# A change to a kernel

A Trainium2 kernel in raw Bass. Each change is traced through the code before it is run; then its result is given, and at the end why.

## The inputs

From the reference program:

~~~python
kernel_name = 'mk_perceiver_d2_seqx_r4_9baca3'
~~~

The reference program's inputs, by name, type and shape:

~~~text
x: float32 [1, 128, 256]
ctx_1024: float32 [1, 12544, 256]
mask_BxSxS2_bf1: bool [1, 128, 12544]
L0_xattn_Wq: float32 [256, 256]
L0_xattn_Wkv: float32 [256, 512]
L0_xattn_Wo: float32 [256, 256]
L0_attn_Wq: float32 [256, 768]
L0_attn_Wk: float32 [256, 768]
L0_attn_Wv: float32 [256, 1536]
L0_attn_Wg: float32 [256, 1536]
L0_attn_Wo: float32 [1536, 256]
L0_attn_conv_q: float32 [768, 4]
L0_attn_conv_k: float32 [768, 4]
L0_attn_conv_v: float32 [1536, 4]
L0_attn_Wgk: float32 [256, 12]
L0_attn_Wb: float32 [256, 12]
L0_attn_b_b: float32 [12]
L0_attn_A_log: float32 [12]
L0_attn_dt_bias: float32 [12]
L0_attn_g_norm_weight: float32 [128]
L0_ffn_router_w: float32 [8, 256]
L0_ffn_router_b: float32 [8]
L0_ffn_expert_w: float32 [8, 256, 256]
L0_ffn_expert_b: float32 [8, 256]
L1_xattn_Wq: float32 [256, 256]
L1_xattn_bq: float32 [256]
L1_xattn_Wk: float32 [256, 256]
L1_xattn_bk: float32 [256]
L1_xattn_Wv: float32 [256, 256]
L1_xattn_bv: float32 [256]
L1_attn_Wqkv: float32 [768, 256]
L1_attn_Wout: float32 [256, 256]
L1_attn_Wgate: float32 [256, 256]
L1_attn_bgate: float32 [256]
L1_attn_decay_param: float32 [16]
L1_ffn_Wg: float32 [256, 8]
L1_ffn_bg: float32 [8]
L1_ffn_We: float32 [8, 256, 256]
L1_ffn_be: float32 [8, 256]
~~~

## The kernel

This version passes the check below. Parts that the changes do not touch are left out, as marked.

~~~python
from contextlib import ExitStack
import concourse.bass as bass
from concourse import mybir
F32 = mybir.dt.float32
BF16 = mybir.dt.bfloat16
U8 = mybir.dt.uint8
ALU = mybir.AluOpType
ACT = mybir.ActivationFunctionType
AX = mybir.AxisListType
P = 128
D = 256
DC = D // P
M = 12544
# ... lines 14 to 40 left out
GH = 4
# ... lines 42 to 44 left out
E = 8
HL, DL = 16, 16
def build(nc, a, out):
# ... lines 48 to 50 left out
    def S(name):
        if name not in sems:
            sems[name] = nc.alloc_semaphore(name)
        return sems[name]
# ... lines 55 to 64 left out
    def nth(name):
        counts[name] = counts.get(name, 0) + 1
        return counts[name]
    def bc(ap, axis, shape):
        return ap.unsqueeze(axis).to_broadcast(shape)
    def wcols(w, c=DC):
        return w.rearrange("(c p) n -> p c n", c=c)
    def sb(st, name, shape, dt=F32):
        return st.enter_context(nc.sbuf_tensor(name, shape, dt))
    def running_maximum(dve, x, c, s, mx, top, run, reads, steps):
        dve.wait_ge(S("smread" + x), reads * (c + 1))
        dve.tensor_reduce(top[:], mx[:], AX.X, ALU.max).then_inc(S("maxstep" + x), 1)
        dve.wait_ge(S("maxstep" + x), steps * c + 1)
        dve.tensor_tensor(run[:, s], run[:, 1 - s], top[:], ALU.max).then_inc(S("maxstep" + x), 1)
        dve.wait_ge(S("maxstep" + x), steps * c + 2)
    with ctx:
        psum = ctx.enter_context(nc.psum_tensor("bank", [P, 8, 512], F32))
        bank = [psum[:, i, :] for i in range(8)]
        bankb = [b.bitcast(BF16) for b in bank]
        keep = ctx.enter_context(ExitStack())
        xres = sb(keep, "xres", [P, D])
        ident = sb(keep, "ident", [P, P])
# ... lines 87 to 93 left out
        stats = sb(keep, "stats", [P, 6])
        mv = sb(keep, "mv", [P, 2])
        rstd = sb(keep, "rstd", [P, 1])
        xn = sb(keep, "xn", [P, D])
        hT = sb(keep, "hT", [P, DC, P])
        def ln_dve(dve, tag):
            dve.bn_stats(stats[:], xres[:]).then_inc(S(tag + "_stats"), 1)
            dve.wait_ge(S(tag + "_stats"), nth(tag + "_stats"))
            dve.bn_aggr(mv[:], stats[:]).then_inc(S(tag + "_var"), 1)
            dve.wait_ge(S(tag + "_var"), nth(tag + "_var"))
            dve.wait_ge(S(tag + "_rstd"), 2)
            dve.tensor_scalar(xn[:], xres[:], mv[:, 0:1], rstd[:, 0:1], ALU.subtract, ALU.mult).then_inc(S(tag + "_xn"), 1)
            dve.wait_ge(S(tag + "_xn"), nth(tag + "_xn"))
        def ln_pool(pool, tag):
            pool.wait_ge(S(tag + "_var"), 1)
            pool.tensor_scalar(rstd[:], mv[:, 1:2], LN_EPS, None, ALU.add).then_inc(S(tag + "_rstd"), 1)
            pool.wait_ge(S(tag + "_rstd"), nth(tag + "_rstd"))
            pool.tensor_tensor(rstd[:], rstd[:], mhalf[:, 0:1], ALU.pow).then_inc(S(tag + "_rstd"), 1)
# ... lines 112 to 117 left out
        def spin(pe, b, n):
            for _ in range(n):
                pe.matmul(bank[b][:, 0:P], ident[:], ident[:], start=True, stop=True)
        def ln_act(act, tag, b):
            act.wait_ge(S(tag + "_xnT"), 1)
            act.copy(hT[:].rearrange("p k t -> p (k t)"), bank[b][:, 0:D]).then_inc(S(tag + "_hT"), 1)
# ... lines 124 to 146 left out
        def load_later_weights(eng, part):
            def get(dst, src):
                eng.dma_start(dst, src).then_inc(S("gw_in"), 16)
# ... lines 150 to 227 left out
        def load_quarters(eng, tile, m, name):
            rows = m.rearrange("(i t) d -> t i d", t=SQ)
            for j in range(P // SQ):
                eng.dma_start(tile[j * SQ:(j + 1) * SQ], rows[:, :, j * QC:(j + 1) * QC]).then_inc(S(name), 16)
# ... lines 232 to 261 left out
        def first_sync(sp):
            sp.dma_start(xres[:], a["x"].rearrange("b q d -> (b q) d")).then_inc(S("x_in"), 16)
# ... lines 264 to 266 left out
        def first_gpsimd(pool):
            pool.memset(mhalf[:], -0.5).then_inc(S("mhalf"), 1)
            pool.wait_ge(S("mhalf"), 1)
            pool.memset(ident[:], 0.0).then_inc(S("ident"), 1)
            pool.wait_ge(S("ident"), nth("ident"))
            pool.affine_select(out=ident[:], in_=ident[:], compare_op=ALU.not_equal, fill=1.0, base=0,
                                          pattern=[[-1, P]], channel_multiplier=1).then_inc(S("ident"), 1)
            pool.wait_ge(S("ident"), nth("ident"))
# ... lines 275 to 289 left out
        def first_tensor(pe):
            pe.wait_ge(S("ident"), 2)
# ... lines 292 to 317 left out
        with nc.Block() as block:
            @block.gpsimd
            def _(pool):
                first_gpsimd(pool)
                pool.tensor_copy(identb[:], ident[:]).then_inc(S("identb"), 1)
# ... lines 323 to 355 left out
                def parts(c, k):
# ... lines 357 to 364 left out
                    pool.tensor_tensor(kh[:, 1, b], f, kh[:, 0, b], ALU.subtract).then_inc(S("k21"), 1)
                    pool.wait_ge(S("k21"), 4 * c + k + 1)
                    pool.tensor_tensor(f, f, kh[:, 0, b], ALU.subtract).then_inc(S("kr1"), 1)
                    pool.wait_ge(S("kr1"), 4 * c + k + 1)
                    pool.tensor_tensor(kh[:, 2, b], f, kh[:, 1, b], ALU.subtract).then_inc(S("k31"), 1)
# ... lines 370 to 420 left out
            def _(pe):
# ... lines 422 to 510 left out
                def step(c, s, n, plan=PE0):
# ... lines 512 to 532 left out
            def _(dve):
                first_vector(dve)
                def side(op, c, s, n):
# ... lines 536 to 562 left out
                    elif op[0] == "M":
# ... lines 564 to 569 left out
                        dve.tensor_tensor(dm0[:, s], run0[:, 1 - s], run0[:, s], ALU.subtract).then_inc(S("dm0"), 1)
                def rescale(c, s):
                    dve.wait_ge(S("acc0"), 4 * c + 1)
                    dve.wait_ge(S("f0"), c + 1)
                    dve.tensor_tensor(acc0[:], acc0[:], bc(f0[:, s, :], 2, [P, H0, D0 + 1]), ALU.mult).then_inc(S("acc0"), 1)
                    for half in range(2):
                        dve.wait_ge(S("acc0"), 4 * c + 2 + half)
                        dve.tensor_tensor(acc0[:, :, D0], acc0[:, :, D0], den0[:, s, :, half],
                                          ALU.add).then_inc(S("acc0"), 1)
                    dve.wait_ge(S("ob0"), c + 1)
                    dve.tensor_tensor(acc0[:, :, 0:D0], acc0[:, :, 0:D0],
                                      bank[OB][:, 0:D].rearrange("p (h d) -> p h d", h=H0),
                                      ALU.add).then_inc(S("acc0"), 1)
                def penalty(c, s, n):
# ... lines 584 to 586 left out
                    dve.tensor_scalar(pen0[:], mask0[:, s], MASKED, -MASKED, ALU.mult,
                                      ALU.add).then_inc(S("pen0"), 1)
# ... lines 589 to 607 left out
                def step(c, s, n):
# ... lines 609 to 619 left out
                def last(c, s, n):
# ... lines 621 to 628 left out
            def _(act):
                first_scalar(act)
                def side(op, c, s, n):
# ... lines 632 to 639 left out
                    elif op[0] == "W":
                        act.wait_ge(S("WT1_psum"), 1)
                        act.copy(WTq[:].rearrange("p k o -> p (k o)"), bank[OB]).then_inc(S("WT1"), 1)
# ... lines 643 to 670 left out
                    elif op[0] == "F":
                        act.wait_ge(S("dm0"), c + 1)
                        act.activation(f0[:, s, :], dm0[:, s, :], ACT.Exp).then_inc(S("f0"), 1)
                def exps(c, s, half, h):
# ... lines 675 to 678 left out
                def take_exps(t):
                    act.wait_ge(S("pt0"), t + 1)
                    act.wait_ge(S("pv0"), CT * (NCH - 1))
                    act.copy(pT0[:, t].rearrange("p h q -> p (h q)"), bank[SX[t % 4]][:]).then_inc(S("pTa0"), 1)
                def read_out(c):
                    act.wait_ge(S("pv0"), CT * (c + 1))
                    act.wait_ge(S("acc0"), 4 * c + 1)
                    act.copy(ots0[:], bank[OT][:, 0:H0 // 2 * P]).then_inc(S("ots0"), 1)
                for op in ACT0[1:5] + ("W0",) + ACT0[5:]:
                    side(op, 0, 0, 0)
                def step(c, s, n):
# ... lines 690 to 697 left out
                def last(c, s, n):
# ... lines 699 to 748 left out
        def b4(i):
            return bank[i][:].rearrange("p (h t) -> p h t", h=GH)
# ... lines 751 to 755 left out
        with nc.Block() as block:
# ... lines 757 to 764 left out
            def _(pool):
# ... lines 766 to 770 left out
                def add_taps(g):
# ... lines 772 to 774 left out
                    pool.tensor_tensor(c, t[3], t[2], ALU.add).then_inc(S("tapsum"), 1)
                    pool.wait_ge(S("tapsum"), nth("tapsum"))
                    pool.tensor_tensor(c, c, t[1], ALU.add).then_inc(S("tapsum"), 1)
                    pool.wait_ge(S("tapsum"), nth("tapsum"))
                    pool.tensor_tensor(c, c, t[0], ALU.add).then_inc(S("convp"), 1)
# ... lines 780 to 786 left out
                pool.tensor_tensor(DT[:], Ec[:], bc(tri[:], 1, [P, NH, P]), ALU.mult).then_inc(S("DT"), 1)
# ... lines 788 to 792 left out
                pool.tensor_tensor(sg[:], sg[:], bc(gnw[:], 1, [P, NH, DV]), ALU.mult).then_inc(S("sgw"), 1)
# ... lines 794 to 797 left out
            def _(dve):
# ... lines 799 to 802 left out
                dve.reciprocal(rd0[:], rd0[:]).then_inc(S("o0step"), 1)
# ... lines 804 to 807 left out
                dve.tensor_tensor(o3, acc0[:, :, 0:D0], bc(rd0[:], 2, [P, H0, D0]), ALU.mult).then_inc(S("o0"), 1)
                dve.wait_ge(S("o0"), nth("o0"))
                dve.wait_ge(S("x1_psum"), 1)
                dve.tensor_tensor(xres[:], xres[:], bank[6][:, 0:D], ALU.add).then_inc(S("x1"), 1)
# ... lines 812 to 814 left out
                dve.tensor_tensor(gz[:], bank[7][:, 0:2 * NH], gbias[:], ALU.add).then_inc(S("gstep"), 1)
# ... lines 816 to 825 left out
                dve.tensor_scalar(ge[:], ge[:], 1.0, None, ALU.add).then_inc(S("ge1"), 1)
                dve.wait_ge(S("ge1"), nth("ge1"))
                dve.reciprocal(beta[:], ge[:, NH:]).then_inc(S("beta"), 1)
                dve.wait_ge(S("beta"), nth("beta"))
                dve.wait_ge(S("softplus"), 1)
                dve.tensor_tensor(gp[:], gp[:], ge[:, 0:NH], ALU.add).then_inc(S("gstep"), 1)
# ... lines 832 to 835 left out
                dve.tensor_tensor(R[:], bc(tri[:], 1, [P, NH, P]), bc(gk[:], 2, [P, NH, P]), ALU.mult).then_inc(S("R"), 1)
# ... lines 837 to 852 left out
                dve.tensor_scalar(nk[:], bank[ZB[0]][:, 0:NH], 1e-6, None, ALU.add).then_inc(S("nk"), 1)
                dve.wait_ge(S("nk"), 1)
                dve.reciprocal(ck[:], nk[:]).then_inc(S("ck"), 1)
                dve.wait_ge(S("ck"), 1)
                dve.tensor_tensor(ck[:], ck[:], beta[:], ALU.mult).then_inc(S("ck"), 1)
                for g in range(NG):
# ... lines 859 to 862 left out
                    dve.tensor_tensor(U[:, hb(g)], AT[:, hb(g)], bc(level[:, 0], 1, [P, GH, P]), ALU.mult).then_inc(S("Ustep"), 1)
                    dve.wait_ge(S("Ustep"), g + 1)
                    dve.tensor_tensor(U[:, hb(g)], U[:, hb(g)], bc(ident[:], 1, [P, GH, P]), ALU.add).then_inc(S("U1"), 1)
                    dve.wait_ge(S("U1"), g + 1)
                    dve.transpose(X[:, hb(g)], U[:, hb(g)]).then_inc(S("X1"), 1)
                def values_rows(g):
                    dve.wait_ge(S("vT"), g + 1)
                    dve.tensor_tensor(vt[:, hb(g)], b4(SIDE[g]), bc(rk[:, hb(g)], 2, [P, GH, P]), ALU.mult).then_inc(S("vt"), 1)
# ... lines 871 to 873 left out
                for n in range(1, NL + 1):
                    for g in range(NG):
# ... lines 876 to 879 left out
                        dve.tensor_tensor(Z[:, hb(g)], b4(ZB[g]), bc(level[:, n], 1, [P, GH, P]), ALU.mult).then_inc(S("Z"), 1)
                    if n == NL:
                        query_rows(2)
                    for g in range(NG):
                        dve.wait_ge(S("XZ"), NG * (n - 1) + g + 1)
                        if n < NL:
                            if n == 1:
                                dve.wait_ge(S("X1"), g + 1)
                            dve.tensor_tensor(X[:, hb(g)], X[:, hb(g)], b4(XB[g]), ALU.subtract).then_inc(S("X"), 1)
                        else:
                            dve.wait_ge(S("U"), NG * (NL - 2) + g + 1)
                            dve.tensor_tensor(U[:, hb(g)], U[:, hb(g)], b4(XB[g]), ALU.subtract).then_inc(S("U5"), 1)
                    if n == 3:
                        dve.wait_ge(S("n2q"), 1)
                        dve.tensor_scalar(tq[:], bank[SIDE[0]][:, 0:NH], 1e-6, DV * LN_EPS * DK, ALU.add, ALU.mult).then_inc(S("tq"), 1)
# ... lines 895 to 901 left out
                for g in range(NG):
                    dve.wait_ge(S("dmm"), g + 1)
                    dve.wait_ge(S("w"), g + 1)
                    dve.tensor_tensor(w[HALF:, hb(g)], w[HALF:, hb(g)], b4(ZB[g])[HALF:], ALU.subtract).then_inc(S("dl"), 1)
                dve.wait_ge(S("sgw"), 1)
                dve.wait_ge(S("tq"), 1)
                def normalised(g):
                    dve.wait_ge(S("og"), g + 1)
                    dve.wait_ge(S("rms"), g + 1)
                    dve.tensor_tensor(oh[:, hb(g)], oh[:, hb(g)], bc(ss[:, hb(g)], 2, [P, GH, DV]), ALU.mult).then_inc(S("on"), 1)
                for g in range(NG):
                    dve.wait_ge(S("osq"), g + 1)
                    dve.tensor_reduce(ss[:, hb(g)], Z[:, hb(g)], AX.X, ALU.add).then_inc(S("ss"), 1)
                    dve.wait_ge(S("ss"), 2 * g + 1)
                    dve.tensor_tensor(ss[:, hb(g)], ss[:, hb(g)], tq[:, hb(g)], ALU.add).then_inc(S("ss"), 1)
                    dve.tensor_tensor(oh[:, hb(g)], b4(XB[g]), sg[:, hb(g)], ALU.mult).then_inc(S("og"), 1)
# ... lines 918 to 921 left out
                dve.tensor_tensor(xres[:], xres[:], bank[SIDE[0]][:, 0:D], ALU.add).then_inc(S("x2"), 1)
                dve.wait_ge(S("x2"), nth("x2"))
            @block.scalar
            def _(act):
# ... lines 926 to 933 left out
                def keep_rows(g):
                    b0, n = GROUPS[g]
                    act.wait_ge(S("cproj"), g + 1)
                    act.copy(xpad[:, b0:b0 + n, TAPS - 1:], b4(GBANK[g])[:, 0:n]).then_inc(S("qcopy"), 1)
# ... lines 938 to 952 left out
                def gate(g):
                    act.wait_ge(S("gproj"), g + 1)
                    act.activation(sg[:, hb(g)], b4(SIDE[g]), ACT.Silu).then_inc(S("sg"), 1)
# ... lines 956 to 966 left out
                act.copy(oT0[:].rearrange("p k t -> p (k t)"), bank[7][:, 0:D]).then_inc(S("o0T"), 1)
# ... lines 968 to 971 left out
                act.activation(nA[:], nA[:], ACT.Exp).then_inc(S("nA"), 1)
                act.wait_ge(S("ge_in"), 1)
                act.activation(ge[:], ge[:], ACT.Exp).then_inc(S("ge"), 1)
# ... lines 975 to 986 left out
                for g in range(NG):
                    act.wait_ge(S("dsum"), g + 1)
                    act.activation(Ek[:, hb(g)], b4(DB[g]), ACT.Exp).then_inc(S("Ek"), 1)
# ... lines 990 to 1020 left out
                for g in range(NG):
                    act.wait_ge(S("wmm"), g + 1)
                    act.copy(w[:, hb(g)], b4(XB[g])).then_inc(S("w"), 1)
                for g in range(NG):
                    act.wait_ge(S("zmm"), g + 1)
                    act.copy(Z[HALF:, hb(g)], b4(ZB[g])[HALF:]).then_inc(S("z"), 1)
                for g in range(NG):
                    act.wait_ge(S("omm"), g + 1)
                    act.activation(Z[:, hb(g)], b4(XB[g]), ACT.Square).then_inc(S("osq"), 1)
                def expert(i):
                    act.wait_ge(S("e0T_psum"), i + 1)
                    act.copy(eT0[:, :, i, :], bank[EBANK[i]][:].rearrange("p (k o) -> p k o", k=DC)).then_inc(S("e0T"), 1)
                for i in range(4):
                    expert(i)
                for g in range(NG):
                    act.wait_ge(S("oT_psum"), g + 1)
                    act.copy(oT[:, hb(g)], b4(ZB[g])).then_inc(S("oT"), 1)
# ... lines 1038 to 1043 left out
            def _(pe):
                def heads(g, b, lhs, rhs, name, transpose=False):
                    for j in range(GH):
                        h = g * GH + j
                        o = bank[b][:, j * P:(j + 1) * P]
                        ins = pe.transpose(o, lhs(h), ident[:]) if transpose else \
                            pe.matmul(o, lhs(h), rhs(h), start=True, stop=True)
                    ins.then_inc(S(name), 1)
                def project(g):
                    b0, n = GROUPS[g]
                    for j in range(n):
                        b = b0 + j
                        for k in range(DC):
                            ins = pe.matmul(bank[GBANK[g]][:, j * P:(j + 1) * P], Wc[:, k, b * P:(b + 1) * P], hT[:, k, :],
                                            start=(k == 0), stop=(k == DC - 1))
                    ins.then_inc(S("cproj"), 1)
                def gate(g):
                    for k in range(DC):
                        ins = pe.matmul(bank[SIDE[g]][:], hT[:, k, :], Wg[:, k, g * 512:(g + 1) * 512],
# ... lines 1063 to 1091 left out
                spin(pe, 4, 2)
                pe.wait_ge(S("o0"), 1)
                for k in range(DC):
                    ins = pe.transpose(bank[7][:, k * P:(k + 1) * P], o0[:, k * P:(k + 1) * P], ident[:])
# ... lines 1096 to 1104 left out
                spin(pe, 3, 2)
                pe.wait_ge(S("ln1_hT"), 1)
                pe.wait_ge(S("gw_in"), 16 * GW_LOADS)
                for k in range(DC):
                    ins = pe.matmul(bank[7][:, 0:2 * NH], hT[:, k, :], Wgb[:, k, :], start=(k == 0), stop=(k == DC - 1))
# ... lines 1110 to 1122 left out
                spin(pe, 2, 5)
# ... lines 1124 to 1132 left out
                for n in range(1, NL + 1):
                    for g in range(NG):
# ... lines 1135 to 1144 left out
                        heads(g, ZB[g], lambda h: AT[:, h], lambda h: X[:, h], "Zmm")
# ... lines 1146 to 1152 left out
                    for g in range(NG):
# ... lines 1154 to 1156 left out
                        if n < NL:
                            heads(g, XB[g], lambda h: U[:, h], lambda h: Z[:, h], "XZ")
                        else:
                            heads(g, XB[g], lambda h: Z[:, h], lambda h: U[:, h], "XZ")
# ... lines 1161 to 1171 left out
                for g in range(NG):
# ... lines 1173 to 1177 left out
                    heads(g, SIDE[g], lambda h: cv[:, 2 * KB + h], None, "vT", True)
                for g in range(NG):
                    pe.wait_ge(S("U5"), g + 1)
                    pe.wait_ge(S("vt"), g + 1)
                    heads(g, XB[g], lambda h: U[:, h], lambda h: vt[:, h], "wmm")
# ... lines 1183 to 1196 left out
                for g in range(NG):
                    pe.wait_ge(S("dl"), g + 1)
                    heads(g, XB[g], lambda h: at[:, h], lambda h: w[:, h], "omm")
                def expert(i):
                    if i in (2, 3, 7):
                        pe.wait_ge(S("e0T"), EFREED[i])
                    if EBANK[i] in XB and i < 7:
                        pe.wait_ge(S("og"), XB.index(EBANK[i]) + 1)
                    for k in range(DC):
                        for c in range(DC):
                            ins = pe.transpose(bank[EBANK[i]][:, (k * DC + c) * P:(k * DC + c + 1) * P],
                                               ew[:, i * DC + c, k * P:(k + 1) * P], ident[:])
                    ins.then_inc(S("e0T_psum"), 1)
                pe.wait_ge(S("ew0_in"), 16)
                for i in range(4):
                    expert(i)
                for g in range(NG):
                    pe.wait_ge(S("on"), g + 1)
                    heads(g, ZB[g], lambda h: oh[:, h], None, "oT_psum", True)
                    if g == 0:
                        expert(4)
                        expert(5)
                    if g:
                        into_rows(g - 1)
                into_rows(NG - 1)
                expert(6)
                expert(7)
# ... lines 1224 to 1230 stand in the diff
            rw = sb(mo, "rw" + tag, [E, D])
            rb = sb(mo, "rb" + tag, [P, E])
            eb = sb(mo, "eb" + tag, [E, D])
            order = sb(mo, "order" + tag, [P, E])
            lg = sb(mo, "lg" + tag, [P, E])
            lx = sb(mo, "lx" + tag, [P, E])
            best = sb(mo, "best" + tag, [P, 1])
            pick = sb(mo, "pick" + tag, [P, E])
            eq = sb(mo, "eq" + tag, [P, E])
            chosen = sb(mo, "chosen" + tag, [P, E])
# ... lines 1241 to 1246 stand in the diff
                if last:
                    pe.wait_ge(S(n("eT")), 2 * g + 2)
# ... lines 1249 to 1254 stand in the diff
                if router_rows:
                    sp.dma_start(rw[:], router).then_inc(S(n("rw_in")), 16)
                else:
                    sp.dma_start(rwT[:], wcols(router)).then_inc(S(n("rw_in")), 16)
                sp.dma_start(rb[:], router_bias.partition_broadcast(P)).then_inc(S(n("rb_in")), 16)
                sp.dma_start(eb[:], expert_bias).then_inc(S(n("eb_in")), 16)
                if loads:
                    loads(sp)
                if last:
                    sp.wait_ge(S(n("x")), 1)
                    sp.dma_start(out.rearrange("b q d -> (b q) d"), xres[:]).then_inc(S("out"), 16)
                    sp.wait_ge(S("out"), 16)
            def mixture_gpsimd(pool):
                for e in range(E):
                    pool.memset(order[:, e:e + 1], float(E - e)).then_inc(S(n("order")), 1)
                ln_pool(pool, n("ln"))
                if clears:
                    clears(pool)
            def mixture_tensor(pe):
                if last:
                    pe.wait_ge(S(n("eT")), 5)
                spin(pe, 3 if last else 7, 6 if last else 3)
                ln_pe(pe, n("ln"), 0)
                spin(pe, 3 if last else 7, 2)
                pe.wait_ge(S(n("rw_in")), 16)
                if router_rows:
                    for k in range(DC):
                        ins = pe.transpose(bank[1][:, k * E:(k + 1) * E], rw[:, k * P:(k + 1) * P], ident[0:E, 0:E])
                    ins.then_inc(S(n("rwT_psum")), 1)
                    pe.wait_ge(S(n("rwT")), 1)
                pe.wait_ge(S(n("ln_hT")), 1)
                if last:
                    pe.wait_ge(S(n("eT")), E)
# ... lines 1288 to 1300 stand in the diff
                    act.copy(rwT[:].rearrange("p k e -> p (k e)"), bank[1][:, 0:DC * E]).then_inc(S(n("rwT")), 1)
                ln_act(act, n("ln"), 0)
                act.wait_ge(S(n("shifted")), 1)
                act.activation(ex[:], lx[:], ACT.Exp).then_inc(S(n("ex")), 1)
# ... lines 1305 to 1314 stand in the diff
                dve.tensor_scalar(lx[:], lg[:], best[:, 0:1], None, ALU.subtract).then_inc(S(n("shifted")), 1)
                dve.wait_ge(S(n("shifted")), nth(n("shifted")))
                dve.wait_ge(S(n("order")), E)
                for r in range(top):
                    if r:
                        dve.scalar_tensor_tensor(out=lg[:], in0=pick[:], scalar=LOWEST, in1=lg[:], op0=ALU.mult,
                                                     op1=ALU.add).then_inc(S(n("step")), 1)
                        dve.wait_ge(S(n("step")), nth(n("step")))
                        dve.tensor_reduce(best[:], lg[:], AX.X, ALU.max).then_inc(S(n("step")), 1)
                        dve.wait_ge(S(n("step")), nth(n("step")))
                    dve.tensor_scalar(eq[:], lg[:], best[:, 0:1], None, ALU.is_ge).then_inc(S(n("step")), 1)
                    dve.wait_ge(S(n("step")), nth(n("step")))
                    dve.tensor_tensor(eq[:], eq[:], order[:], ALU.mult).then_inc(S(n("step")), 1)
                    dve.wait_ge(S(n("step")), nth(n("step")))
                    dve.tensor_reduce(best[:], eq[:], AX.X, ALU.max).then_inc(S(n("step")), 1)
                    dve.wait_ge(S(n("step")), nth(n("step")))
                    dve.tensor_scalar(pick[:], eq[:], best[:, 0:1], None, ALU.is_ge).then_inc(S(n("step")), 1)
                    dve.wait_ge(S(n("step")), nth(n("step")))
                    if r:
                        dve.tensor_tensor(chosen[:], chosen[:], pick[:], ALU.add).then_inc(S(n("step")), 1)
                        dve.wait_ge(S(n("step")), nth(n("step")))
                    else:
                        dve.tensor_copy(chosen[:], pick[:]).then_inc(S(n("step")), 1)
                        dve.wait_ge(S(n("step")), nth(n("step")))
                dve.wait_ge(S(n("ex")), 1)
                dve.tensor_tensor(wt[:], ex[:], chosen[:], ALU.mult).then_inc(S(n("step")), 1)
                dve.wait_ge(S(n("step")), nth(n("step")))
                dve.tensor_reduce(total[:], ex[:] if top == 1 else wt[:], AX.X, ALU.add).then_inc(S(n("step")), 1)
                dve.wait_ge(S(n("step")), nth(n("step")))
# ... lines 1344 to 1358 stand in the diff
        QAT = DC * 10 * P
        OAT = QAT + H1 * P
        lT = home[:, 0:QAT].rearrange("p (k b o) -> p k b o", k=DC, b=10)
        qrows = home[0:KONES, QAT:OAT].bitcast(BF16).rearrange("r (s h q) -> r s h q", s=2, h=H1)
        ots1 = home[:, OAT:OAT + GH * P]
        o1 = home[:, OAT + GH * P:OAT + GH * P + D]
        blk16 = home[:, OAT + GH * P + D:OAT + GH * P + D + P]
        qf = home[:, OAT + GH * P + D + P:OAT + GH * P + 2 * D + P].rearrange("p (b q) -> p b q", b=DC)
        q3 = home[:, OAT + GH * P + 2 * D + P:OAT + GH * P + 2 * D + P + 3 * DC * P // 2].bitcast(BF16).rearrange(
            "p (t b q) -> p t b q", t=3, b=DC)
        dec = sb(lw, "dec", [P, DC])
        bg = sb(lw, "bg", [P, DC])
        xb = ExitStack()
        acc1 = sb(xb, "acc1", [P, H1, D1 + 1])
        bv1 = sb(xb, "bv1", [P, D])
        rd1 = sb(xb, "rd1", [P, H1])
        l1 = ExitStack()
        R1, PR = 3, 8
        krows = [sb(l1, f"krows{half}", [KONES, R1, H1, HW[half]], BF16) for half in range(2)]
        v1 = sb(l1, "v1", [P, R1, CT, VW])
# ... lines 1379 to 1390 left out
        GPARTS = 4
        def gather(sp, c, half):
            for part in range(GPARTS):
                heads = slice(part * H1 // GPARTS, (part + 1) * H1 // GPARTS)
                sp.dma_start(krows[half][0:KROWS, c % R1, heads].rearrange("r h m -> r (h m)"),
                             kscr[half][c].rearrange("j (d h) b m -> (j d) (h b) m", d=D1)[:, heads].rearrange("r h m -> r (h m)")
# ... lines 1397 to 1401 left out
        def l1_loads(sp):
# ... lines 1403 to 1406 left out
            for c in range(DC):
                sp.dma_start(dec[:, c:c + 1], dp[c].unsqueeze(1).to_broadcast([HL // DC, DL]).unsqueeze(2)
# ... lines 1409 to 1433 left out
        moe0 = experts("moe0", a["L0_ffn_router_w"], True, a["L0_ffn_router_b"], a["L0_ffn_expert_b"], 1, False,
# ... lines 1435 to 1469 left out
        def second_sync(sp):
# ... lines 1471 to 1475 left out
            def late_weights(sp, part):
                if part == 0:
# ... lines 1478 to 1514 left out
        def second_gpsimd(pool):
            def maximum(c):
# ... lines 1517 to 1523 left out
                pool.tensor_tensor(neg1[:], neg1[:], n31[:, 0, 0:H1], ALU.subtract).then_inc(S("maxstep1"), 1)
# ... lines 1525 to 1527 left out
                pool.tensor_tensor(n31[:, 2, 0:H1], neg1[:], n31[:, 1, 0:H1], ALU.subtract).then_inc(S("n31"), 1)
                if some(c - 1):
                    pool.wait_ge(S("f1"), c - 1)
                pool.tensor_tensor(dm1[:, s], run1[:, 1 - s], run1[:, s], ALU.subtract).then_inc(S("dm1"), 1)
            def rescale(c):
                pool.wait_ge(S("acc1"), 2 * c + 1)
                pool.wait_ge(S("f1"), c + 1)
                pool.tensor_tensor(acc1[:], acc1[:], bc(f1[:, c % 2, :], 2, [P, H1, D1 + 1]), ALU.mult).then_inc(S("acc1"), 1)
            def block_mask():
                pool.memset(blk16[:], 1.0).then_inc(S("blk16"), 1)
                pool.wait_ge(S("blk16"), nth("blk16"))
                v = blk16[:].rearrange("p (b u) -> p b u", u=DL)
                pool.affine_select(out=v, in_=v, compare_op=ALU.is_ge, fill=0.0, base=0,
                                              pattern=[[-DL, P // DL], [0, DL]], channel_multiplier=1).then_inc(S("blk16"), 1)
                pool.wait_ge(S("blk16"), nth("blk16"))
                pool.affine_select(out=v, in_=v, compare_op=ALU.is_ge, fill=0.0, base=DL - 1,
                                              pattern=[[DL, P // DL], [0, DL]], channel_multiplier=-1).then_inc(S("blk16"), 1)
# ... lines 1545 to 1561 left out
        def second_tensor(pe):
# ... lines 1563 to 1636 left out
            for b in range(DC):
                for i in range(DC):
                    ins = pe.matmul(bank[5][:, b * P:(b + 1) * P], WTq[:, i, b * P:(b + 1) * P],
                                    hT[:, i, :], start=(i == 0), stop=(i == DC - 1))
            ins.then_inc(S("q1_psum"), 1)
            pe.wait_ge(S("lraw_in"), 48)
            for i, b in enumerate(LB):
                for k in range(DC):
                    for c in range(2):
                        ins = pe.transpose(bank[b][:, (k * 2 + c) * P:(k * 2 + c + 1) * P],
                                           lraw[:, 2 * i + c, k * P:(k + 1) * P], ident[:])
# ... lines 1648 to 1659 left out
            def pick_rows(i):
                pe.wait_ge(S("lT"), (0, 0, 1, 2)[i])
# ... lines 1662 to 1670 left out
            pe.wait_ge(S("lT"), len(LB))
            for n, op in enumerate(PRO1):
# ... lines 1673 to 1682 left out
                elif n > len(PRO1) - 5:
                    spin(pe, 6, 2)
# ... lines 1685 to 1702 left out
        def second_vector(dve):
            def query():
                dve.wait_ge(S("q1_psum"), 1)
                for b in range(DC):
                    dve.tensor_scalar(qf[:, b], bank[5][:, b * P:(b + 1) * P], b1[:, 0, b:b + 1], S1,
                                                ALU.add, ALU.mult).then_inc(S("qf"), 1)
# ... lines 1709 to 1711 left out
                dve.tensor_tensor(qf[:], qf[:], q3[:, 0], ALU.subtract).then_inc(S("qf"), 1)
# ... lines 1713 to 1715 left out
                dve.tensor_tensor(q3[:, 2], qf[:], q3[:, 1], ALU.subtract).then_inc(S("q3"), 1)
# ... lines 1717 to 1734 left out
            def add_values(c):
                dve.wait_ge(S("acc1"), 2 * c + 2)
                dve.wait_ge(S("ob1"), c + 1)
                dve.tensor_tensor(acc1[:], acc1[:],
                                  bank[sm_bank(("R", c, 0))].rearrange("p (h d) -> p h d", h=H1)[:, :, 0:D1 + 1],
                                  ALU.add).then_inc(S("acc1"), 1)
# ... lines 1741 to 1747 left out
            ln_dve(dve, "ln2")
            dve.wait_ge(S("bv1_in"), 16)
            dve.tensor_tensor(xres[:], xres[:], bv1[:], ALU.add).then_inc(S("x3"), 1)
# ... lines 1751 to 1763 left out
        def second_scalar(act):
            def rows_of_maximum(c):
                act.wait_ge(S("mt1"), c + 1)
                act.copy(n3T1[:, c % 2, :], bankb[sm_bank(("M", c, 0))][0:3 * HP, 0:P]).then_inc(S("n3T1"), 1)
                act.wait_ge(S("dm1"), c + 1)
                act.activation(f1[:, c % 2, :], dm1[:, c % 2, :], ACT.Exp).then_inc(S("f1"), 1)
            def softmax(c, u):
# ... lines 1771 to 1774 left out
                act.activation(p1[:, g % PR, :], bank[ST1[g % 3]][:], ACT.Exp).then_inc(S("exp1"), 1)
            ln_act(act, "ln2", 4)
            for i, b in enumerate(LB):
                act.wait_ge(S("lT_psum"), i + 1)
                act.copy(lT[:, :, 2 * i:2 * i + 2, :], bank[b][:].rearrange("p (k c o) -> p k c o", k=DC, c=2)
                         ).then_inc(S("lT"), 1)
            for i in range(NPICK):
                act.wait_ge(S("qpick_psum"), i + 1)
                act.copy(qrows[0:KROWS, 0].rearrange("r (b l) q -> r l b q", b=DC)[:, 2 * i:2 * i + 2],
                         bank[PBANK[i]][0:KROWS].rearrange("r (l b q) -> r l b q", l=2, b=DC)).then_inc(S("qpicked"), 1)
            def take_late(i):
# ... lines 1786 to 1788 left out
                act.copy(v1late[:, i, 0:H1 * (D1 + 1)].rearrange("p (h d) -> p h d", h=H1)[:, :, 0:D1],
# ... lines 1790 to 1793 left out
            act.activation(dec[:], dec[:], ACT.Exp, scale=-1.0).then_inc(S("edec"), 1)
# ... lines 1795 to 1798 left out
                softmax(0, u)
            for c in range(NCH):
                for t in range(CT):
                    for k in range(SLOTS):
                        if k < 2:
                            for u in (4 * t + 2 * k + 4, 4 * t + 2 * k + 5):
                                if u < UNITS:
                                    softmax(c, u)
                                elif c + 1 < NCH:
                                    softmax(c + 1, u - UNITS)
                        for kind, d, h in plan1(c, t, k):
                            if kind == "M":
                                rows_of_maximum(d)
        moe0[0].close()
        l1.close()
        la = ExitStack()
        eT1 = sb(la, "eT1", [P, DC, E, D])
        qkv = sb(la, "qkv", [P, 6, P])
        ng = sb(la, "ng", [P, 4, P])
# ... lines 1818 to 1830 stand in the diff
            dve.wait_ge(S("lstep"), nth("lstep"))
            o3 = o1[:].rearrange("p (h d) -> p h d", h=H1)
            dve.tensor_tensor(o3, acc1[:, :, 0:D1], bc(rd1[:], 2, [P, H1, D1]), ALU.mult).then_inc(S("lstep"), 1)
            dve.wait_ge(S("lstep"), nth("lstep"))
            dve.tensor_tensor(xres[:], xres[:], o1[:], ALU.add).then_inc(S("lstep"), 1)
            dve.wait_ge(S("lstep"), nth("lstep"))
            ln_dve(dve, "ln3")
            dve.wait_ge(S("edec"), 1)
            dve.tensor_scalar(dec[:], dec[:], 1.0, None, ALU.add).then_inc(S("decstep"), 1)
            dve.wait_ge(S("decstep"), nth("decstep"))
            dve.reciprocal(dec[:], dec[:]).then_inc(S("decstep"), 1)
# ... lines 1842 to 1892 stand in the diff
            expert(2)
            act.wait_ge(S("gate_psum"), 1)
            for c in range(DC):
                act.activation(gl[:, c], bank[6][:, c * P:(c + 1) * P], ACT.Sigmoid,
                               bias=bg[:, c:c + 1]).then_inc(S("gate"), 1)
# ... lines 1898 to 1903 stand in the diff
                for k in range(DC):
                    for c in range(DC):
# ... lines 1906 to 1947 stand in the diff
                moe0[1](sp)
                second_sync(sp)
                sp.wait_ge(S("ln3_xn"), 1)
                moe1[1](sp)
            @block.gpsimd
            def _(pool):
                moe0[2](pool)
                second_gpsimd(pool)
                linear_gpsimd(pool)
                moe1[2](pool)
            @block.tensor
            def _(pe):
                moe0[3](pe)
                second_tensor(pe)
                linear_tensor(pe)
                moe1[3](pe)
            @block.scalar
            def _(act):
                moe0[4](act)
                second_scalar(act)
                linear_scalar(act)
                moe1[4](act)
            @block.vector
            def _(dve):
# ... lines 1972 to 1974 left out
                moe1[5](dve)
        moe1[0].close()
        la.close()
# ... lines 1978 to 1996 left out
~~~

## The check

Each version is built for the chip and then run in the instruction-level simulator with its race detector on. The run must end, and the outputs must be finite and agree with the reference within bounds. A version can fail by a data race, a semaphore race, a deadlock, NaN or inf, wrong values, a read of memory that it has not written, or a refusal by the build. The simulator fills memory that was never written with NaN and refuses most reads of bytes that still belong to an earlier tile.

## Change 1, to the kernel above

~~~diff
--- before.py
+++ after.py
@@ -1224,7 +1224,7 @@
         gd.close()
         xa.close()
         gw.close()
-        def experts(tag, router, router_rows, router_bias, expert_bias, top, last, loads=None, clears=None, turned=None):
+        def experts(tag, router, router_rows, router_bias, expert_bias, top, last, loads=None, clears=None, turned=None, x=xres):
             mo = ExitStack()
             eT = turned
             rwT = sb(mo, "rwT" + tag, [P, DC, E])
@@ -1241,6 +1241,7 @@
             ex = sb(mo, "ex" + tag, [P, E])
             total = sb(mo, "total" + tag, [P, 1])
             wt = sb(mo, "wt" + tag, [P, E])
+            wr = sb(mo, "wr" + tag, [P, E])
             wtT = rw[:, 0:P]
             n = lambda name: tag + name
             def product(pe, g):
@@ -1249,6 +1250,11 @@
                 b = (5, 6, 7, 0)[g]
                 for k in range(DC):
                     ins = pe.matmul(bank[b][:], hT[:, k, :], eT[:, k, 2 * g:2 * g + 2].rearrange("p e o -> p (e o)"),
+                                    start=(k == 0), stop=(k == DC - 1))
+                ins.then_inc(S(n("y")), 1)
+            def single_product(pe, e):
+                for k in range(DC):
+                    ins = pe.matmul(bank[0][:, e % 2 * D:(e % 2 + 1) * D], hT[:, k, :], eT[:, k, e, :],
                                     start=(k == 0), stop=(k == DC - 1))
                 ins.then_inc(S(n("y")), 1)
             def mixture_sync(sp):
@@ -1288,13 +1294,15 @@
                 for k in range(DC):
                     ins = pe.matmul(bank[2][:, 0:E], hT[:, k, :], rwT[:, k, :], start=(k == 0), stop=(k == DC - 1))
                 ins.then_inc(S(n("logits_psum")), 1)
-                for g in range(E // 2):
+                for g in range(E // 2 - 1):
                     product(pe, g)
                 pe.wait_ge(S(n("wt")), 1)
                 pe.transpose(bank[1][0:E, 0:P], wt[:], ident[:]).then_inc(S(n("wtT_psum")), 1)
+                single_product(pe, E - 2)
                 pe.wait_ge(S(n("wtT")), 1)
                 pe.wait_ge(S(n("eb_in")), 16)
                 pe.matmul(bank[2][:, 0:D], wtT[:], eb[:], start=True, stop=True).then_inc(S(n("bias_psum")), 1)
+                single_product(pe, E - 1)
             def mixture_scalar(act):
                 if router_rows:
                     act.wait_ge(S(n("rwT_psum")), 1)
@@ -1305,10 +1313,18 @@
                 act.wait_ge(S(n("wtT_psum")), 1)
                 act.copy(wtT[:], bank[1][0:E, 0:P]).then_inc(S(n("wtT")), 1)
             def mixture_vector(dve):
-                ln_dve(dve, n("ln"))
+                dve.bn_stats(stats[:], x[:]).then_inc(S(n("ln_stats")), 1)
+                dve.wait_ge(S(n("ln_stats")), 1)
+                dve.bn_aggr(mv[:], stats[:]).then_inc(S(n("ln_var")), 1)
+                dve.wait_ge(S(n("ln_var")), 1)
+                dve.tensor_scalar(xn[:], x[:], mv[:, 0:1], None, ALU.subtract).then_inc(S(n("ln_xn")), 1)
+                if x is not xres:
+                    dve.tensor_copy(xres[:], x[:]).then_inc(S(n("x_copy")), 1)
                 dve.wait_ge(S(n("rb_in")), 16)
+                dve.wait_ge(S(n("ln_rstd")), 2)
                 dve.wait_ge(S(n("logits_psum")), 1)
-                dve.tensor_tensor(lg[:], bank[2][:, 0:E], rb[:], ALU.add).then_inc(S(n("step")), 1)
+                dve.scalar_tensor_tensor(out=lg[:], in0=bank[2][:, 0:E], scalar=rstd[:, 0:1], in1=rb[:], op0=ALU.mult,
+                                         op1=ALU.add).then_inc(S(n("step")), 1)
                 dve.wait_ge(S(n("step")), nth(n("step")))
                 dve.tensor_reduce(best[:], lg[:], AX.X, ALU.max).then_inc(S(n("step")), 1)
                 dve.wait_ge(S(n("step")), nth(n("step")))
@@ -1344,15 +1360,23 @@
                 dve.reciprocal(total[:], total[:]).then_inc(S(n("step")), 1)
                 dve.wait_ge(S(n("step")), nth(n("step")))
                 dve.tensor_scalar(wt[:], wt[:], total[:, 0:1], None, ALU.mult).then_inc(S(n("wt")), 1)
-                dve.wait_ge(S(n("wt")), nth(n("wt")))
+                dve.wait_ge(S(n("wt")), 1)
+                dve.tensor_scalar(wr[:], wt[:], rstd[:, 0:1], None, ALU.mult).then_inc(S(n("wr")), 1)
+                dve.wait_ge(S(n("wr")), 1)
+                if x is not xres:
+                    dve.wait_ge(S(n("x_copy")), 1)
                 for e in range(E):
-                    dve.wait_ge(S(n("y")), e // 2 + 1)
+                    if e == E - 1:
+                        dve.wait_ge(S(n("bias_psum")), 1)
+                        dve.tensor_tensor(xres[:], xres[:], bank[2][:, 0:D], ALU.add).then_inc(S(n("step")), 1)
+                        dve.wait_ge(S(n("step")), nth(n("step")))
+                    dve.wait_ge(S(n("y")), e // 2 + 1 + e // (E - 1))
                     dve.scalar_tensor_tensor(out=xres[:], in0=bank[(5, 6, 7, 0)[e // 2]][:, (e % 2) * D:(e % 2 + 1) * D],
-                                                 scalar=wt[:, e:e + 1], in1=xres[:], op0=ALU.mult, op1=ALU.add).then_inc(S(n("step")), 1)
-                    dve.wait_ge(S(n("step")), nth(n("step")))
-                dve.wait_ge(S(n("bias_psum")), 1)
-                dve.tensor_tensor(xres[:], xres[:], bank[2][:, 0:D], ALU.add).then_inc(S(n("x")), 1)
-                dve.wait_ge(S(n("x")), nth(n("x")))
+                                                 scalar=wr[:, e:e + 1], in1=xres[:], op0=ALU.mult, op1=ALU.add
+                                                 ).then_inc(S(n("step" if e < E - 1 else "x")), 1)
+                    if e < E - 1:
+                        dve.wait_ge(S(n("step")), nth(n("step")))
+                dve.wait_ge(S(n("x")), 1)
             return mo, mixture_sync, mixture_gpsimd, mixture_tensor, mixture_scalar, mixture_vector
         lw = ExitStack()
         lraw = sb(lw, "lraw", [P, 10, D])
@@ -1818,13 +1842,15 @@
         kvp = sb(la, "kvp", [P, DC, P])
         scan = sb(la, "scan", [P, 4, P])
         qs = sb(la, "qs", [P, DC, P])
-        rden = sb(la, "rden", [P, DC, P])
+        den = sb(la, "den", [P, HL])
         ol = sb(la, "ol", [P, DC, P])
         gl = sb(la, "gl", [P, DC, P])
         spare = sb(la, "spare", [P, 1])
         EB = (0, 1, 2, 7)
         def linear_gpsimd(pool):
             ln_pool(pool, "ln3")
+        def two_blocks(i):
+            return bank[i][:, 0:D].rearrange("p (c t) -> p c t", c=DC)
         def linear_vector(dve):
             dve.wait_ge(S("acc1"), 2 * NCH + 1)
             dve.reciprocal(rd1[:], acc1[:, :, D1]).then_inc(S("lstep"), 1)
@@ -1842,51 +1868,57 @@
             dve.wait_ge(S("decstep"), nth("decstep"))
             dve.tensor_scalar(dec[:], dec[:], 1e-8, None, ALU.max).then_inc(S("dec"), 1)
             dve.wait_ge(S("dec"), 1)
-            q4 = qkv[:, 0:4]
+            q, k, v = (qkv[:, DC * i:DC * i + DC] for i in range(3))
+            eq, ek = ng[:, 0:DC], ng[:, DC:2 * DC]
             dve.wait_ge(S("qkv_psum"), 1)
-            dve.tensor_scalar(ng[:], b4(3), 0.0, None, ALU.min).then_inc(S("ng"), 1)
-            dve.wait_ge(S("eng"), 1)
-            dve.scalar_tensor_tensor(out=q4, in0=b4(3), scalar=0.0, in1=ng[:], op0=ALU.max,
-                                     op1=ALU.add).then_inc(S("phi"), 1)
-            dve.wait_ge(S("phi"), 1)
+            dve.tensor_scalar(gl[:], two_blocks(3), 0.0, None, ALU.max).then_inc(S("pos"), 1)
+            dve.wait_ge(S("pos"), nth("pos"))
+            dve.wait_ge(S("exps"), 1)
+            dve.scalar_tensor_tensor(out=k, in0=ek, scalar=1.0, in1=gl[:], op0=ALU.min, op1=ALU.add).then_inc(S("phi"), 1)
+            dve.wait_ge(S("phi"), nth("phi"))
             for c in range(DC):
                 d = dec[:, c:c + 1].to_broadcast([P, P])
-                dve.tensor_tensor_scan(scan[:, 2 + c], d, qkv[:, 2 + c], 0.0, ALU.mult, ALU.add).then_inc(S("lstep"), 1)
-                dve.wait_ge(S("lstep"), nth("lstep"))
-                dve.tensor_tensor(qs[:, c], qkv[:, c], scan[:, 2 + c], ALU.mult).then_inc(S("qs"), 1)
+                dve.tensor_tensor_scan(scan[:, 2 + c], d, k[:, c], 0.0, ALU.mult, ALU.add).then_inc(S("kscan"), 1)
+            dve.wait_ge(S("qkv_psum"), 2)
+            dve.tensor_scalar(ol[:], two_blocks(4), 0.0, None, ALU.max).then_inc(S("pos"), 1)
+            dve.wait_ge(S("pos"), nth("pos"))
+            dve.wait_ge(S("exps"), 2)
+            dve.scalar_tensor_tensor(out=q, in0=eq, scalar=1.0, in1=ol[:], op0=ALU.min, op1=ALU.add).then_inc(S("phi"), 1)
+            dve.wait_ge(S("phi"), nth("phi"))
+            dve.wait_ge(S("kscan"), DC)
+            dve.tensor_tensor(qs[:], q, scan[:, 2:4], ALU.mult).then_inc(S("qs"), 1)
             dve.wait_ge(S("vl"), 1)
-            dve.tensor_tensor(kvp[:], qkv[:, 2:4], qkv[:, 4:6], ALU.mult).then_inc(S("lstep"), 1)
+            dve.tensor_tensor(kvp[:], k, v, ALU.mult).then_inc(S("lstep"), 1)
             dve.wait_ge(S("lstep"), nth("lstep"))
             for c in range(DC):
                 d = dec[:, c:c + 1].to_broadcast([P, P])
-                dve.tensor_tensor_scan(scan[:, c], d, kvp[:, c], 0.0, ALU.mult, ALU.add).then_inc(S("lstep"), 1)
-                dve.wait_ge(S("lstep"), nth("lstep"))
-            dve.tensor_tensor(ol[:], qkv[:, 0:2], scan[:, 0:2], ALU.mult).then_inc(S("lstep"), 1)
+                dve.tensor_tensor_scan(scan[:, c], d, kvp[:, c], 0.0, ALU.mult, ALU.add).then_inc(S("vscan"), 1)
             dve.wait_ge(S("den_psum"), 1)
-            dve.tensor_scalar(rden[:], bank[5][:, 0:D].rearrange("p (c t) -> p c t", c=DC), 1e-6, None, ALU.max).then_inc(S("lstep"), 1)
-            dve.wait_ge(S("lstep"), nth("lstep") + 1)
-            dve.reciprocal(rden[:], rden[:]).then_inc(S("rden"), 1)
-            dve.wait_ge(S("rden"), nth("rden"))
-            dve.tensor_tensor(ol[:], ol[:], rden[:], ALU.mult).then_inc(S("ol"), 1)
-            dve.wait_ge(S("ol"), nth("ol"))
-            dve.tensor_tensor(kvp[:], ol[:], qkv[:, 4:6], ALU.subtract).then_inc(S("mixstep"), 1)
+            dve.tensor_scalar(den[:], bank[5][:, D:D + HL], 1e-6, None, ALU.max).then_inc(S("lstep"), 1)
+            dve.wait_ge(S("lstep"), nth("lstep"))
+            dve.reciprocal(den[:], den[:]).then_inc(S("rden"), 1)
+            dve.wait_ge(S("vscan"), DC)
+            dve.tensor_tensor(ol[:], q, scan[:, 0:2], ALU.mult).then_inc(S("lstep"), 1)
+            dve.wait_ge(S("lstep"), nth("lstep"))
+            dve.wait_ge(S("rden_psum"), 1)
+            dve.tensor_tensor(ol[:], ol[:], two_blocks(3), ALU.mult).then_inc(S("ol"), 1)
+            dve.wait_ge(S("ol"), 1)
+            dve.tensor_tensor(kvp[:], ol[:], v, ALU.subtract).then_inc(S("mixstep"), 1)
             dve.wait_ge(S("mixstep"), nth("mixstep"))
             dve.wait_ge(S("gate"), DC)
-            dve.tensor_tensor(kvp[:], kvp[:], gl[:], ALU.mult).then_inc(S("mixstep"), 1)
-            dve.wait_ge(S("mixstep"), nth("mixstep"))
-            dve.tensor_tensor(kvp[:], kvp[:], qkv[:, 4:6], ALU.add).then_inc(S("mixed"), 1)
+            dve.tensor_tensor(kvp[:], kvp[:], gl[:], ALU.mult).then_inc(S("mixed"), 1)
             dve.wait_ge(S("x5_psum"), 1)
-            dve.tensor_tensor(xres[:], xres[:], bank[5][:, 0:D], ALU.add).then_inc(S("x5"), 1)
-            dve.wait_ge(S("x5"), nth("x5"))
         def linear_scalar(act):
             def expert(i):
                 act.wait_ge(S("moe1eT_psum"), i + 1)
                 act.copy(eT1[:, :, i, :], bank[EB[i % 4]][:].rearrange("p (k o) -> p k o", k=DC)).then_inc(S("moe1eT"), 1)
             ln_act(act, "ln3", 0)
-            act.wait_ge(S("ng"), 1)
-            act.activation(ng[:], ng[:], ACT.Exp).then_inc(S("eng"), 1)
+            act.wait_ge(S("qkv_psum"), 1)
+            act.activation(ng[:, DC:2 * DC], two_blocks(3), ACT.Exp).then_inc(S("exps"), 1)
             act.wait_ge(S("qkv_psum"), 2)
-            act.copy(qkv[:, 4:6], bank[4][:, 0:D].rearrange("p (c t) -> p c t", c=2)).then_inc(S("vl"), 1)
+            act.activation(ng[:, 0:DC], two_blocks(4), ACT.Exp).then_inc(S("exps"), 1)
+            act.wait_ge(S("qkv_psum"), 3)
+            act.copy(qkv[:, 2 * DC:3 * DC], two_blocks(5)).then_inc(S("vl"), 1)
             expert(0)
             expert(1)
             act.activation(spare[:], bg[:, 0:1], ACT.Sigmoid)
@@ -1898,6 +1930,8 @@
             for i in range(3, E):
                 expert(i)
         def linear_tensor(pe):
+            def wout(k):
+                return lT[:, k, 6:8, :].rearrange("p c o -> p (c o)")
             def expert(i):
                 if i >= 4:
                     pe.wait_ge(S("moe1eT"), i - 3)
@@ -1906,42 +1940,52 @@
                         ins = pe.transpose(bank[EB[i % 4]][:, (k * DC + c) * P:(k * DC + c + 1) * P],
                                            ew[:, i * DC + c, k * P:(k + 1) * P], ident[:])
                 ins.then_inc(S("moe1eT_psum"), 1)
-            spin(pe, 6, 9)
+            spin(pe, 6, 17)
             ln_pe(pe, "ln3", 0)
             spin(pe, 6, 2)
             pe.wait_ge(S("ln3_hT"), 1)
-            for b in range(6):
-                o = bank[3][:, b * P:(b + 1) * P] if b < 4 else bank[4][:, (b - 4) * P:(b - 3) * P]
-                for k in range(DC):
-                    ins = pe.matmul(o, lT[:, k, b, :], hT[:, k, :], start=(k == 0), stop=(k == DC - 1))
-                if b in (3, 5):
-                    ins.then_inc(S("qkv_psum"), 1)
+            for i, part in ((3, 1), (4, 0), (5, 2)):
+                for c in range(DC):
+                    for k in range(DC):
+                        ins = pe.matmul(bank[i][:, c * P:(c + 1) * P], lT[:, k, DC * part + c, :], hT[:, k, :],
+                                        start=(k == 0), stop=(k == DC - 1))
+                ins.then_inc(S("qkv_psum"), 1)
             pe.wait_ge(S("moe1ew_in"), 16)
             expert(0)
             expert(1)
-            spin(pe, 6, 7)
-            pe.wait_ge(S("qs"), DC)
-            pe.matmul(bank[5][:, 0:D], blk16[:], qs[:].rearrange("p c t -> p (c t)"), start=True,
-                      stop=True).then_inc(S("den_psum"), 1)
+            spin(pe, 6, 5)
+            pe.wait_ge(S("qs"), 1)
+            for c in range(DC):
+                ins = pe.matmul(bank[5][:, D + c * (HL // DC):D + (c + 1) * (HL // DC)], qs[:, c, :],
+                                blk16[:].rearrange("p (h d) -> p h d", d=DL)[:, :, 0], start=True, stop=True)
+            ins.then_inc(S("den_psum"), 1)
+            pe.wait_ge(S("vl"), 1)
+            pe.matmul(bank[4][:, 0:D], ident[:], xres[:], start=True, stop=False)
+            for k in range(DC):
+                pe.matmul(bank[4][:, 0:D], qkv[:, 2 * DC + k, :], wout(k), start=False, stop=False)
+            pe.wait_ge(S("rden"), 1)
+            for c in range(DC):
+                heads = den[:, c * (HL // DC):(c + 1) * (HL // DC)]
+                ins = pe.matmul(bank[3][:, c * P:(c + 1) * P], bc(heads, 2, [P, HL // DC, DL]), ident[:], start=True, stop=True)
+            ins.then_inc(S("rden_psum"), 1)
             expert(2)
-            expert(3)
-            spin(pe, 6, 10)
+            spin(pe, 6, 3)
             pe.wait_ge(S("ol"), 1)
             for b in range(DC):
                 for k in range(DC):
                     ins = pe.matmul(bank[6][:, b * P:(b + 1) * P], lT[:, k, 8 + b, :], ol[:, k, :],
                                     start=(k == 0), stop=(k == DC - 1))
             ins.then_inc(S("gate_psum"), 1)
+            expert(3)
             expert(4)
-            expert(5)
             pe.wait_ge(S("mixed"), 1)
             for k in range(DC):
-                ins = pe.matmul(bank[5][:, 0:D], kvp[:, k, :], lT[:, k, 6:8, :].rearrange("p c o -> p (c o)"),
-                                start=(k == 0), stop=(k == DC - 1))
+                ins = pe.matmul(bank[4][:, 0:D], kvp[:, k, :], wout(k), start=False, stop=(k == DC - 1))
             ins.then_inc(S("x5_psum"), 1)
+            expert(5)
             expert(6)
             expert(7)
-        moe1 = experts("moe1", a["L1_ffn_Wg"], False, a["L1_ffn_bg"], a["L1_ffn_be"], 2, True, turned=eT1)
+        moe1 = experts("moe1", a["L1_ffn_Wg"], False, a["L1_ffn_bg"], a["L1_ffn_be"], 2, True, turned=eT1, x=bank[4][:, 0:D])
         with nc.Block() as block:
             @block.sync
             def _(sp):
~~~

### Trace

1. Inventory, in diff order.
 - `experts` gains `x=xres`.
 - `wr` [P, E] is added.
 - `single_product` writes half of bank 0 and increments `y`.
 - `mixture_tensor` runs three `product` calls, then experts 6 and 7 singly around the bias matmul.
 - `mixture_vector` inlines the LayerNorm without rstd, copies `x` into `xres`, scales logits and weights by `rstd`, and adds the bias before expert 7.
 - `rden` becomes `den` [P, 16]; `two_blocks` is added.
 - `linear_vector` and `linear_scalar` read k from bank 3, q from bank 4 and v from bank 5, with semaphores `pos`, `exps`, `phi`, `kscan`, `vscan`.
 - `linear_tensor` reorders the projections, puts the denominator in bank 5 columns 256:272, the reciprocal in bank 3, and residual plus output in bank 4.
 - `moe1` takes `x=bank[4][:, 0:D]`.

2. Does the deferred rstd keep the values? `xn` is x minus mean, so `hT` lacks rstd. The logits are `bank[2]*rstd + rb`, and `wr = wt*rstd` scales each product. The bias matmul uses `wt`. Both layers come out algebraically equal to the old form. Pool writes `rstd` twice, and `wait_ge(S(n("ln_rstd")), 2)` precedes the first read.

3. Do the `y` counts match? Products 0, 1 and 2 give 1, 2, 3, expert 6 gives 4 and expert 7 gives 5. The waits `e // 2 + 1 + e // (E - 1)` are 1,1,2,2,3,3,4,5. Expert 6 reads bank 0 columns 0:256 and expert 7 reads 256:512, exactly where they were written. `x` is incremented once and the output DMA waits for 1. Each `step` increment has its `nth`, including the one at e=7.

4. Is bank 0 ordered between the two halves? DVE reads 0:256 at y≥4. PE writes 256:512 after `wtT` and `eb_in`, and neither waits for that read. DVE waits for `bias_psum` only at e=7, after issuing the e=6 read. The bytes are disjoint, but the bank and the quadrants are the same and nothing orders the accesses. The Trainium skill's PSUM page says that different columns of one bank still collide across engines. In time, DVE first performs six accumulations while PE performs a transpose and a few matmuls, so an actual overlap is possible rather than certain.

5. Are k and q right? `gl=max(k,0)` waits for `qkv_psum` 1, `ek=exp(k)` is counted by `exps` 1, and `phi` computes `min(exp,1)+max(x,0)`, which is elu+1. For q the waits are `qkv_psum` 2, `pos` 2, `exps` 2 and `phi` 2. The later rewrite of `gl` by ACT waits for `gate_psum`, which follows `ol`, so its old reader has finished.

6. Are bank 3's readers kept apart? DVE has `wait_ge(S("qkv_psum"), 1)` and `tensor_scalar(gl[:], two_blocks(3), ...)`. ACT has `wait_ge(S("qkv_psum"), 1)` and `activation(ng[:, DC:2 * DC], two_blocks(3), ACT.Exp)`. Both become ready at the same increment. DVE waits for `exps` only after its `pos` instruction, and ACT never waits for `pos`. Both span 256 fp32 columns on all 128 partitions. If both queues are idle at that increment, they run together.

7. The PSUM page says that a ScalarE read and a VectorE read of one bank and quadrant at once raise `PSUM_COLLISION`, reads against reads included. The previous version had DVE read bank 3 into `ng`, and ACT exponentiated that SBUF tensor, so this pair is new. The same shape recurs in bank 4: `two_blocks(4)` is read by DVE and ACT, both after `qkv_psum` 2.

8. Is bank 5 ordered for the denominator? PE waits for `qs` 1 and writes columns 256:272. `qs` follows `exps` 2, but DVE waits for `vl` only after `qs`, and PE's own wait for `vl` stands after the denominator matmuls. ACT's `copy(qkv[:, 2 * DC:3 * DC], two_blocks(5))` may therefore still be reading columns 0:256. This is another unordered write and read in one bank. Eight transposes and five spins normally put the copy earlier, but no semaphore says so.

9. Does the denominator have the right shape? `qs[:, c, :]` is K=128, M=128 and the strided `blk16` column is K=128, N=8, giving head sums per token. After the reciprocal, the broadcast stationary [P, 8, 16] has M=128, and the identity returns `[feature, token]`. The rewrite of bank 3 follows `qs`, which covers `phi` and both bank 3 reads. `den` is read after `rden` 1. A zero step in the stationary operand stays inside the free dimensions; the Trainium skill does not forbid it.

10. Does the bank 4 accumulation survive? The first matmul has `start=True` with `xres`. The v products and the later `kvp` products have `start=False`. Experts use banks 0, 1, 2 and 7, the gate uses bank 6, and the reciprocal uses bank 3. No other clear reaches bank 4. The sum is x + vW + (gate·(o−v))W, as needed. Both readers of q finished before `qs`, and `mixed` gates the last matmuls.

11. Is `xres` safe? Its previous write precedes `ln3_xn` and hence PE's `ln3_hT` wait. The new copy runs after `x5_psum`, so PE has finished reading it. `x_copy` is awaited before the first accumulation. The scans are awaited with `kscan` 2 and `vscan` 2 before use.

12. Weighing: arithmetic, counts and waits close, and no deadlock or unwritten read appears. The exposure is bank sharing. The strongest case is the paired read of bank 3 released by one increment, repeated in bank 4, with the bank 5 and bank 0 write/read pairs behind it. These are bank conflicts that nothing orders. Doubt remains because every pair is read/read or byte-disjoint, and a detector going by bytes would accept them. The forecast is a data race of the PSUM bank kind.

Verdict before the run: it fails with a data race (chance of passing: 47 in 100).

### Result

The version was refused by the build.

~~~text
AssertionError: matmul: the stationary operand (lhsT) lowers to [[16, 128], [1, 8], [0, 16]], which must be a [K, M] pattern with exactly one free dimension (got 3 dims including the partition dim); slice or rearrange lhsT so its free dims merge (the compiler back end: "RHS AP can only have one free dimension")
  line 2038, in kernel: build(nc, args, result)
  line 2002, in build: @block.tensor
  line 2006, in _: linear_tensor(pe)
  line 1969, in linear_tensor: ins = pe.matmul(bank[3][:, c * P:(c + 1) * P], bc(heads, 2, [P, HL // DC, DL]), ident[:], start=True, stop=True)
~~~

## Trying a fix

The build refuses the reciprocal's matmul at line 1969: its stationary operand `bc(heads, 2, [P, HL // DC, DL])` lowers to `[[16, 128], [1, 8], [0, 16]]`. The first pair is the partition step of `den`, 16 elements a row; `[1, 8]` walks eight heads and `[0, 16]` repeats each head 16 times. A step of 1 over 8 and a step of 0 over 16 cannot merge, so two free dimensions remain where one is allowed. The change's `bc(heads, ...)` line set this off. A repair can store the repeated reciprocals densely before PE reads them. `ng[:, 0:DC]` can hold them: its last printed reader is q's `phi`, which DVE awaits. DVE may read `den` through the zero step, and PE then takes `ng[:, c, :]`. The other new stationary operands have one free dimension.

~~~diff
--- before.py
+++ after.py
@@ -1897,5 +1897,6 @@
             dve.tensor_scalar(den[:], bank[5][:, D:D + HL], 1e-6, None, ALU.max).then_inc(S("lstep"), 1)
             dve.wait_ge(S("lstep"), nth("lstep"))
-            dve.reciprocal(den[:], den[:]).then_inc(S("rden"), 1)
+            dve.reciprocal(ng[:, 0:DC].rearrange("p c (h d) -> p (c h) d", d=DL),
+                           bc(den[:], 2, [P, HL, DL])).then_inc(S("rden"), 1)
             dve.wait_ge(S("vscan"), DC)
             dve.tensor_tensor(ol[:], q, scan[:, 0:2], ALU.mult).then_inc(S("lstep"), 1)
@@ -1966,6 +1967,5 @@
             pe.wait_ge(S("rden"), 1)
             for c in range(DC):
-                heads = den[:, c * (HL // DC):(c + 1) * (HL // DC)]
-                ins = pe.matmul(bank[3][:, c * P:(c + 1) * P], bc(heads, 2, [P, HL // DC, DL]), ident[:], start=True, stop=True)
+                ins = pe.matmul(bank[3][:, c * P:(c + 1) * P], ng[:, c, :], ident[:], start=True, stop=True)
             ins.then_inc(S("rden_psum"), 1)
             expert(2)
~~~

Each stationary slice is now 128 adjacent elements, so the refused pattern is gone, and `ident` still turns token rows into feature rows. The `rden` wait covers the new write, no count changes, and no space is added. `reciprocal` with a repeated input and the split-and-merge `rearrange` are small build risks. The larger one is the bank sharing of trace steps 4, 6, 7 and 8, which the refusal kept from being run; a detector going by bytes would accept it. Chance of passing: 73 in 100.

The patched version failed with a data race.

~~~text
PsumBankConflict: PSUM bank conflict (core 0): DVE READ(bank) and the earlier PE WRITE(bank) both use PSUM bank 0, partitions 0-31, and nothing orders them: the earlier instruction is PE instruction #1412 and engine DVE is only synchronized with PE instructions through #1409. Two engines may not access one 2048-byte PSUM bank within the same 32-partition quadrant at the same time, reads included and whether or not their bytes overlap (here partitions 0-127 on PE and 0-127 on DVE): the bank is one single-ported RAM per partition and the hardware does not arbitrate. On trn2 the NEFF runs to completion and NRT reports TRAINIUM_NC_ERROR_TYPE_PSUM_COLLISION (NRT_EXEC_COMPLETED_WITH_ERR, code 1004), a colliding read can return corrupted data and a colliding Activation or DVE write is mostly dropped; measured for every pairing of a PE write, an Activation read or write and a DVE read or write in one block, clean across quadrants and across banks. Order the two with a semaphore wait, or put them on different banks. (neuron-cc's scheduler fences such pairs, in a pass concourse does not run; T
~~~

### A second try, on top of the first

The refusal is gone, and a fault that it hid now shows, the one trace step 4 found. DVE reads bank 0 while PE instruction #1412 writes it, and DVE is synchronized with PE only through #1409. Likely #1409 ends expert 6's product and #1412 expert 7's, with the bias matmul between: at e=6 the wait `e // 2 + 1 + e // (E - 1)` gives 4, while expert 7's `y` is the fifth. The check goes by bank, so the pairs of steps 6 to 8 fall too. DVE has to wait for both halves; a divisor of `E - 2` gives 5 at e=6 and e=7. ACT's reads of banks 3 and 4 need DVE's `pos` 1 and 2, and PE's `vl` wait must precede the denominator's write to bank 5. The message is cut after "T".

~~~diff
--- before.py
+++ after.py
@@ -1371,5 +1371,5 @@
                         dve.tensor_tensor(xres[:], xres[:], bank[2][:, 0:D], ALU.add).then_inc(S(n("step")), 1)
                         dve.wait_ge(S(n("step")), nth(n("step")))
-                    dve.wait_ge(S(n("y")), e // 2 + 1 + e // (E - 1))
+                    dve.wait_ge(S(n("y")), e // 2 + 1 + e // (E - 2))
                     dve.scalar_tensor_tensor(out=xres[:], in0=bank[(5, 6, 7, 0)[e // 2]][:, (e % 2) * D:(e % 2 + 1) * D],
                                                  scalar=wr[:, e:e + 1], in1=xres[:], op0=ALU.mult, op1=ALU.add
@@ -1916,6 +1916,8 @@
             ln_act(act, "ln3", 0)
             act.wait_ge(S("qkv_psum"), 1)
+            act.wait_ge(S("pos"), 1)
             act.activation(ng[:, DC:2 * DC], two_blocks(3), ACT.Exp).then_inc(S("exps"), 1)
             act.wait_ge(S("qkv_psum"), 2)
+            act.wait_ge(S("pos"), 2)
             act.activation(ng[:, 0:DC], two_blocks(4), ACT.Exp).then_inc(S("exps"), 1)
             act.wait_ge(S("qkv_psum"), 3)
@@ -1957,9 +1959,9 @@
             spin(pe, 6, 5)
             pe.wait_ge(S("qs"), 1)
+            pe.wait_ge(S("vl"), 1)
             for c in range(DC):
                 ins = pe.matmul(bank[5][:, D + c * (HL // DC):D + (c + 1) * (HL // DC)], qs[:, c, :],
                                 blk16[:].rearrange("p (h d) -> p h d", d=DL)[:, :, 0], start=True, stop=True)
             ins.then_inc(S("den_psum"), 1)
-            pe.wait_ge(S("vl"), 1)
             pe.matmul(bank[4][:, 0:D], ident[:], xres[:], start=True, stop=False)
             for k in range(DC):
~~~

PE reaches expert 7 after `wtT` and `eb_in` alone, so waiting for five `y` cannot deadlock. Each `pos` increment precedes the `exps` wait that DVE makes, so ACT and DVE alternate without a cycle, and `vl` needs only the third projection. Banks 0, 3, 4 and 5 are then ordered at every printed pair. What remains is a conflict resting on left-out lines, or a value outside the bounds, since the reordered sums have not yet been compared. Chance of passing: 84 in 100.

The patched version passed the check.

The passing run confirms the dense operand and that the added waits together suffice for the check; the patched version was not run on a chip. The patch cures both faults. Only bank 0's conflict was reported, so the hunks for banks 3, 4 and 5 are unproven singly. It gives up the overlap of expert 7's product with DVE's e=6 accumulation. "DVE has to wait for both halves" is too strong: another bank for expert 7 would do. "DVE reads bank 0 while PE instruction #1412 writes it" is too strong as well: the message reports that nothing orders the two, not that they ran at the same moment. Nor does `vl` need only the third projection: its copy stands behind both exponentials in ScalarE's queue, and so behind `pos` 2. PE's wait for `qs` already needs both exponentials, so the moved wait still closes no cycle.

## Why change 1 failed

By the message's rule a stationary operand has exactly one free dimension. These two free dimensions, over 8 and over 16, merge only if the outer step equals the inner step times the inner count; a repeat of step 0 inside a step of 1 does not meet that. Before the change no printed lhsT was a broadcast view: `rden` was [P, DC, P], and DVE multiplied with it directly.

The second fault falls under the Trainium skill's PSUM page: two engines may not access one bank and quadrant at once, disjoint bytes and paired reads included. Before the change, `y` 4 covered the whole of bank 0, ScalarE exponentiated `ng` in SBUF, and v stood in bank 4, apart from the denominator in bank 5.

On a chip. The build refuses this version, so no program exists and nothing reaches a chip.

The trace in hindsight. Step 9 reached the exact operand, "the broadcast stationary [P, 8, 16] has M=128", and counted only its elements. It then closed on "the Trainium skill does not forbid it", which does not show that the build accepts the operand. Writing out the pattern would have shown a second free dimension.

Step 12 left the build out of its ranking, although a refusal there precedes any schedule. Its forecast of a bank race was therefore wrong for this version's result, yet right about what stood behind it: once the operand was dense, the check reported the bank 0 pair of step 4. The doubt that a detector might go by bytes is answered by that report, which counts accesses by bank.

Steps 6, 7 and 8 hold from the code, but no run reported their pairs by name. The patched version orders them as well: ScalarE reads banks 3 and 4 after `pos`, and TensorE waits for `vl` before the denominator goes into bank 5.

To carry over. When a change passes a broadcast or rearranged view as a matmul's stationary operand, write out its [step, count] pairs and check that the free dimensions merge into one; a correct element count does not show it. A refusal by the build also leaves every ordering fault behind it untested, so mend the unordered bank pairs together with the operand.
